# A change to a kernel

A Trainium2 kernel in raw Bass. Each change is traced through the code before it is run; then its result is given, and at the end why.

## The kernel

This version passes the check below. Parts that the changes do not touch are left out, as marked.

~~~python
from contextlib import ExitStack
import numpy as np
import concourse.bass as bass
from concourse import mybir
F32 = mybir.dt.float32
I32 = mybir.dt.int32
U32 = mybir.dt.uint32
BF16 = mybir.dt.bfloat16
F16 = mybir.dt.float16
ALU = mybir.AluOpType
ACT = mybir.ActivationFunctionType
AX_X = mybir.AxisListType.X
P = 128
B, S, D = 4, 256, 256
CTX = 128
T = B * S
TILES = T // P
# ... lines 18 to 22 left out
TWO_PI = 2.0 * np.pi
SIN_SCALE = float(np.float32(TWO_PI * (1 - 2e-7)))
ROUND = 1.5 * 2.0 ** 23
N_STATE, D_CONV, DT_RANK = 16, 4, 8
X_DBL = DT_RANK + 2 * N_STATE
MX_BLOCK, FP8_MAX = 32, 448.0
STAGE_SEMS = 64
class Order:
    def __init__(self, sem):
        self.sem, self.made, self.turn = sem, 0, None
    def mark(self, ins):
        self.made += 1
        ins.then_inc(self.sem, 1)
    def wait(self, eng):
        eng.wait_ge(self.sem, self.made if self.turn is None else self.turn + self.made)
    def link(self, eng, ins):
        self.mark(ins)
        self.wait(eng)
class Machine:
# ... lines 42 to 51 left out
        self.psum = ctx.enter_context(nc.psum_tensor("psum", [P, 4 * PAIR], F32))
# ... lines 53 to 64 left out
    def sb(self, name, shape, dt=F32):
        return self.ctx.enter_context(self.nc.sbuf_tensor(name, shape, dt))
    def sem(self, name):
# ... lines 68 to 70 left out
        assert self.stage_sems <= STAGE_SEMS
        return self.ctx.enter_context(self.nc.semaphore(name, num=self.first_stage_sem + self.stage_sems - 1))
    def pair(self, i, rows=P):
        return self.psum[0:rows, i * PAIR:(i + 1) * PAIR]
    def weight(self, group, name, shape):
# ... lines 76 to 92 left out
def norm_vector(m, dve, n, meanwhile=None):
    nc, o = m.nc, m.dve_order
    for half in range(2):
        tiles = range(half * TILES // 2, (half + 1) * TILES // 2)
        for t in tiles:
            o.mark(nc.vector.bn_stats(m.stats[:, t, :], m.resid[:, t, :]))
        for t in tiles:
            dve.wait_ge(o.sem, o.made - len(tiles) + 1 + t - tiles[0])
# ... lines 101 to 104 left out
    for t in range(TILES):
        if t % (TILES // 2) == 0:
            dve.wait_ge(m.rstd_ready, 2 * n + 1 + t // (TILES // 2))
        nc.vector.tensor_scalar(m.h[:, t, :], m.resid[:, t, :], m.moments[:, t, 0:1], m.rstd[:, 1, t:t + 1],
                                ALU.subtract, ALU.mult).then_inc(m.h_ready, 1)
# ... lines 110 to 112 left out
        tiles = slice(half * TILES // 2, (half + 1) * TILES // 2)
# ... lines 114 to 144 left out
    def pair(self, name, rows=P):
# ... lines 146 to 155 left out
def project(m, pe, jobs, name, w, rhs, chunks, rows=P, turn=None):
# ... lines 157 to 192 left out
def linear_attention(m, n, j):
# ... lines 194 to 199 left out
    sums = [m.sb(f"l0_sum{i}", [P, T]) for i in range(2)]
# ... lines 201 to 203 left out
    with nc.Block(name="l0_attn") as block:
# ... lines 205 to 223 left out
        def _(act):
            norm_scalar(m, act, j)
            for c in range(KD):
                for i, x in enumerate("qk"):
# ... lines 228 to 231 left out
                    nc.scalar.activation(e[i][:], jobs.pair(name), ACT.Exp).then_inc(phi_in, 1)
                    nc.scalar.activation(r[i][:], jobs.pair(name), ACT.Relu).then_inc(jobs.empty(name), 1)
        @block.vector
        def _(dve):
# ... lines 236 to 238 left out
            for c in range(KD):
# ... lines 240 to 243 left out
                o.wait(dve)
# ... lines 245 to 251 left out
                o.wait(dve)
                for i in range(2):
                    o.mark(nc.vector.tensor_tensor(sums[i][:], e[0][:], sums[i][:], ALU.mult))
                o.wait(dve)
# ... lines 256 to 259 left out
def state_space(m, layer, n):
# ... lines 261 to 271 left out
    two = m.sb(g + "two", [P, 1])
# ... lines 273 to 278 left out
    SLOTS = 4
    bc = [m.sb(g + f"bc{i}", [P, 2, T]) for i in range(SLOTS)]
    scratch = nc.dram_tensor(g + "scratch", (X_DBL, T), F32).ap()
# ... lines 282 to 290 left out
    with nc.Block(name=g + "block") as block:
        @block.sync
        def _(sp):
# ... lines 294 to 296 left out
            rows = scratch[DT_RANK:X_DBL, :].rearrange("(a n) t -> n a t", n=N_STATE)
            for s in range(SLOTS):
                sp.dma_start(bc[s][:], rows[s].partition_broadcast(P)).then_inc(bc_in[s], 16)
            with sp.Fori(1, GROUPS) as i:
                for s in range(SLOTS):
                    sp.wait_ge(read_ready, (i * SLOTS + s - SLOTS + 2) * KD)
                    src = rows[bass.ds(i * SLOTS + s, 1)].rearrange("o a t -> (o a) t")
                    sp.dma_start(bc[s][:], src.partition_broadcast(P)).then_inc(bc_in[s], 16)
        @block.gpsimd
        def _(pool):
# ... lines 307 to 314 left out
            o.wait(pool)
# ... lines 316 to 329 left out
        def _(pe):
# ... lines 331 to 369 left out
            for q in range(2):
                for b in range(2 * q, 2 * q + 2):
                    for lh in range(2):
                        for c in range(KD):
                            at = q * PAIR + (2 * (b % 2) + lh) * D + c * P
                            src = conv[:, c, b * S + lh * P:b * S + (lh + 1) * P]
# ... lines 376 to 378 left out
        def _(act):
# ... lines 380 to 399 left out
            m.act_order.wait(act)
            for c in range(KD):
                nc.scalar.activation(t_sq[:, c, :], t_sq[:, c, :], ACT.Exp, scale=-1.0).then_inc(act_dt, 1)
# ... lines 403 to 415 left out
        def _(dve):
            o = m.dve_order
            dve.sem_inc(scanned, KD)
            dve.sem_inc(read_ready, KD)
# ... lines 420 to 444 left out
            dve.sem_inc(summed, KD)
# ... lines 446 to 472 left out
    times(p, 2.0, relu, ALU.mult, ALU.add, out=delta).then_inc(delta_ready, 1)
ROUTED_BY = 9
GROUP = 4
# ... lines 476 to 484 left out
def experts(m, n, j, tag, routed, top, rows, chunks, ahead, shared=0, normalize=False, floor=None):
    nc = m.nc
    E = routed
    R = routed + (1 if shared else 0)
    K = top
    F = rows * chunks
    PAD = 8 - top
    BLOCKS = -(-((K * T + E * (P - 1)) // P) // GROUP) * GROUP
    GROUPS = BLOCKS // GROUP
# ... lines 494 to 500 stand in the diff
    combine = sb(tag + "combine", [P, TILES, E])
    probs = sb(tag + "probs", [P, TILES, routed + PAD])
# ... lines 503 to 524 stand in the diff
    block16, lane16 = (sb(tag + s, [P, K, TILES], F16) for s in ("block16", "lane16"))
    number16 = sb(tag + "number16", [P, TILES], F16)
    lane_hot = ring("lane_hot", [P, P, TILES], 2, F16)
    block_hot = ring("block_hot", [P, BLOCKS, TILES], 2, F16)
    token_of = sb(tag + "token_of", [P, BLOCKS + 2], U32)
    token_now = ring("token_now", [P, 2], 2, U32)
    open_gate = sb(tag + "open_gate", [P, TILES]) if shared else None
    shared_y = ring("shared_y", [P, D], 2) if shared else None
    up = ring("up", [P, F], 2) if shared else None
# ... lines 534 to 536 left out
    w_down = sb(tag + "w_down", [rows, ahead, chunks, D])
    place = lambda b: b & (ahead - 1)
    shared_place = lambda e: ahead - shared + e
    silu = ring("silu", [P, F], 2)
    gated = ring("gated", [P, F], 2)
    gatedT = ring("gatedT", [rows, chunks, P], 2)
# ... lines 543 to 546 left out
    y_rows = nc.dram_tensor(tag + "y_rows", (BLOCKS * P, D), F32).ap()
    y_groups = y_rows.rearrange("(g b p) d -> g b p d", b=GROUP, p=P)
    bank = lambda i: m.psum[:, i * 512:(i + 1) * 512]
    logits = bank(4)[:, 0:TILES * R].rearrange("p (t e) -> p t e", e=R)
    rank = bank(5)[:, 0:TILES * E]
    counts = bank(6)[:, 0:E]
    owner_row = bank(6)[:, 0:P]
    table = bank(4)[:, 0:BLOCKS]
    xT_ps = [bank(i)[:, 0:D].rearrange("p (k t) -> p k t", t=P) for i in (0, 1)]
    in_ps = [bank(i)[:, 0:2 * F] for i in (2, 3)]
    gT_ps = [bank(i)[0:rows, 0:chunks * P].rearrange("p (c t) -> p c t", t=P) for i in (4, 5)]
    y_ps = [bank(i)[:, 0:D] for i in (6, 7)]
    (routed_ready, less_max, exps, shared_ready, goes_ready, counted, owner_ready, owners_filled, lists_ready,
     lanes_ready, tokens_ready, tabled, table_ready, h_stored, token_ready, x_turned, xT_ready,
     in_done, silu_done, gate_done, g_turned, gT_ready, down_done, y_ready, filled, may_gather, may_load,
     accumulated) = (
        sem(s) for s in ("logits", "less_max", "exps", "shared", "goes", "counted", "owner", "owners_filled",
                         "lists", "lanes", "tokens", "tabled", "table", "h_stored", "token", "x_turned",
                         "xT", "in_done", "silu", "gate", "g_turned", "gT", "down_done", "y", "filled",
                         "may_gather", "may_load", "accumulated"))
    in_loaded, down_loaded, y_stored = (
        [sem(f"{s}{i}") for i in range(GROUP)] for s in ("in_loaded", "down_loaded", "y_stored"))
    x_loaded, back_loaded = m.gather_sems[tag]
    UNITS = shared * TILES
    if shared:
        assert shared == GROUP
        s_in_ps = [bank(i)[:, 0:2 * F] for i in (0, 1)]
        s_gT_ps = bank(2)[0:rows, 0:chunks * P].rearrange("p (c t) -> p c t", t=P)
        s_y_ps = [bank(i)[:, 0:D] for i in (3, 7)]
        s_in, s_silu, s_gate, s_turned, s_gT, s_down, s_weighed, s_added = (
            sem(s) for s in ("s_in", "s_silu", "s_gate", "s_turned", "s_gT", "s_down", "s_weighed", "s_added"))
    EARLIER = 16 if shared else 0
    def source(name, e):
        return m.dram[tag + name][bass.ds(e, 1)].rearrange("o p x -> (o p) x")
    def shared_tensor(pe, u):
        if u < UNITS:
            t, e = divmod(u, shared)
# ... lines 584 to 591 left out
        if 1 <= u <= UNITS:
# ... lines 593 to 596 left out
            for c in range(chunks):
                ins = nc.tensor.transpose(s_gT_ps[:, c, :], gated[v % 2][:, c * rows:(c + 1) * rows], m.ident[:])
            ins.then_inc(s_turned, 1)
        if u >= 2:
            t, e = divmod(u - 2, shared)
# ... lines 602 to 610 left out
    def shared_scalar(act):
        act.wait_ge(shared_ready, 1)
        for u in range(UNITS + 3):
# ... lines 614 to 624 left out
            if u >= shared and u % shared == 2:
                t = u // shared - 1
                act.wait_ge(s_down, (t + 1) * shared)
# ... lines 628 to 643 left out
    def group_count(eng):
        eng.wait_ge(lists_ready, 2)
        return eng.value_load(more_turns[0:1, 0:1], min_val=0, max_val=GROUPS - FEWEST) + FEWEST
    with nc.Block(name=tag + "block") as block:
        @block.sync
        def _(sp):
            for e in range(shared):
                at = shared_place(e)
                sp.dma_start(w_in[:, at, :, :].rearrange("p c x -> p (c x)"), source("w_in", routed + e)).then_inc(in_loaded[e], 16)
                sp.dma_start(w_down[:, at, :, :].rearrange("p c x -> p (c x)"), source("w_down", routed + e)).then_inc(
                    down_loaded[e], 16)
            def fetch(base, s, first, e):
                for w, name, used, loaded in ((w_in, "w_in", in_done, in_loaded), (w_down, "w_down", down_done, down_loaded)):
                    if first and shared and base + s >= ahead - shared:
                        sp.wait_ge(s_in if w is w_in else s_down, UNITS - shared + s + 1)
                    if not first:
                        sp.wait_ge(used, base + (s - ahead + 1))
                        sp.sem_inc(may_load, 1)
                    if not first or base or shared:
                        sp.wait_ge(loaded[s], base * (16 // GROUP) + (16 if shared else 0))
                    sp.sem_inc(may_load, 1)
# ... lines 665 to 683 left out
        def _(pool):
# ... lines 685 to 692 left out
            def next_tokens(i, s, first):
                half = (s + 1) // 2 % 2
                if half == 0 or not first:
                    for k in range(2):
                        pool.wait_ge(x_loaded[2 * half + k], i * 16 + (16 if half == 0 else 0))
                        pool.sem_inc(may_gather, 1)
                nc.gpsimd.tensor_copy(token_now[half][:], token_of[:, bass.ds(i * GROUP + s + 1, 2)]).then_inc(token_ready, 1)
            def gather(i, s, first):
                pool.wait_ge(token_ready, i * 2 + (1 + (s + 1) // 2 if s % 2 == 0 else (s + 1) // 2))
                pool.sem_inc(may_gather, 1)
                if not first:
                    pool.wait_ge(x_turned, i * GROUP + (s - GROUP + 1))
                    pool.sem_inc(may_gather, 1)
# ... lines 706 to 715 left out
            for s in range(GROUP):
                pool.wait_ge(y_stored[s], groups * 16 + 16)
                pool.sem_inc(may_gather, 1)
            for q in range(K * TILES):
                t, c = divmod(q, K)
                if q >= BACKS:
                    pool.wait_ge(accumulated, q - BACKS + 1)
# ... lines 723 to 726 left out
        def _(pe):
            norm_tensor(m, pe, n)
            m.wait_weights(pe, tag)
            for t in range(TILES):
                if t % 4 == 0:
                    wait_hT(m, pe, j, half=t // 4)
                for k in range(KD):
                    ins = nc.tensor.matmul(logits[:, t, :], lhsT=m.hT[:, k, t * P:(t + 1) * P], rhs=router[:, k, :],
                                           start=(k == 0), stop=(k == KD - 1))
            ins.then_inc(routed_ready, 1)
# ... lines 737 to 753 stand in the diff
                    ins = nc.tensor.matmul(table, lhsT=lane_hot[c % 2][:, :, t], rhs=block_hot[c % 2][:, :, t],
                                           start=(c + t == 0), stop=(c == K - 1 and t == TILES - 1))
                ins.then_inc(tabled, 1)
# ... lines 757 to 763 stand in the diff
                    list_tokens(u - ROUTED_BY - 14)
            if shared:
# ... lines 766 to 773 stand in the diff
            def step(base, s, first, last):
                turn = lambda d: base * (16 // GROUP) + ((s - d) // GROUP + 1) * 16 + (EARLIER if d else 0)
                if not last:
                    pe.wait_ge(x_loaded[s % GROUP], turn(0))
                    if not first or s >= 2:
                        pe.wait_ge(xT_ready, base + (s - 1))
                    for k in range(KD):
                        ins = nc.tensor.transpose(xT_ps[s % 2][:, k, :], x[s % GROUP][:, k * P:(k + 1) * P], m.ident[:])
# ... lines 782 to 792 left out
                if (not first or s >= 2) and (not last or s < 2):
# ... lines 794 to 797 left out
                    for c in range(chunks):
                        ins = nc.tensor.transpose(gT_ps[d % 2][:, c, :], gated[d % 2][:, c * rows:(c + 1) * rows],
                                                  m.ident[:])
# ... lines 801 to 808 left out
                        ins = nc.tensor.matmul(y_ps[d % 2], lhsT=gatedT[d % 2][:, c, :], rhs=w_down[:, bass.ds(place(base + d), 1), c, :].rearrange("p o x -> p (o x)"),
                                               start=(c == 0), stop=(c == chunks - 1))
                    ins.then_inc(down_done, 1)
            by_steps(pe, groups, step, 3)
        @block.scalar
        def _(act):
# ... lines 815 to 826 stand in the diff
            act.wait_ge(filled, (GROUPS - FEWEST) * 16)
            def step(base, s, first, last):
                if not last:
                    act.wait_ge(x_turned, base + (s + 1))
                    if not first or s >= 2:
                        act.wait_ge(in_done, base + (s - 1))
# ... lines 833 to 839 left out
                if not first:
                    d = s - 4
                    act.wait_ge(y_ready, base + (d + 2))
                    dst = y_rows.rearrange("(b p) d -> b p d", p=P)[bass.ds(base + d, 1)].rearrange("o p d -> (o p) d")
                    act.dma_start(dst, y[d % GROUP][:]).then_inc(y_stored[d % GROUP], 16)
            by_steps(act, groups, step, 4)
# ... lines 846 to 928 stand in the diff
            o.mark(nc.vector.tensor_copy(block16[:], block_of[:]))
            o.link(dve, nc.vector.scalar_tensor_tensor(out=lane16[:], in0=block_of[:], scalar=-float(P), in1=slot[:],
                                                       op0=ALU.mult, op1=ALU.add))
            for c in range(K):
                if c >= 2:
                    dve.wait_ge(tabled, c - 1)
                o.mark(nc.vector.tensor_tensor(block_hot[c % 2][:], counting[:, 0:BLOCKS, :],
                                               block16[:, c, :].unsqueeze(1).to_broadcast([P, BLOCKS, TILES]), ALU.is_equal))
                nc.vector.tensor_tensor(lane_hot[c % 2][:], counting[:], lane16[:, c, :].unsqueeze(1).to_broadcast([P, P, TILES]),
                                        ALU.is_equal).then_inc(lanes_ready, 1)
                dve.wait_ge(o.sem, o.made)
# ... lines 940 to 948 stand in the diff
                if (not first or s >= 2) and (not last or s < 2):
                    d = s - 2
                    dve.wait_ge(g_turned, base + (d + 1))
                    if not first or d >= 2:
                        dve.wait_ge(down_done, base + (d - 1))
                    nc.vector.tensor_copy(gatedT[d % 2][:], gT_ps[d % 2]).then_inc(gT_ready, 1)
# ... lines 955 to 966 left out
                    nc.vector.tensor_copy(y[d % GROUP][:], y_ps[d % 2]).then_inc(y_ready, 1)
            by_steps(dve, groups, step, 3)
            if normalize:
                o.link(dve, nc.vector.tensor_reduce(row[:], combine[:, :, 0:routed], AX_X, ALU.add))
                if floor is not None:
                    o.link(dve, nc.vector.tensor_scalar(row[:], row[:], floor, None, ALU.max))
# ... lines 973 to 979 stand in the diff
                if c:
                    dve.wait_ge(accumulated, q)
                nc.vector.scalar_tensor_tensor(
                    out=m.resid[:, t, :], in0=back[q % BACKS], scalar=weight[:, c, t:t + 1], in1=m.resid[:, t, :],
                    op0=ALU.mult, op1=ALU.add).then_inc(accumulated, 1)
def rotate(m, dve, jobs, name, swapped, cos, sin, tmp, out, bias=(None, None)):
    nc, o = m.nc, m.dve_order
    for x, table, t, b in ((name, cos, tmp[0], bias[0]), (swapped, sin, tmp[1], bias[1])):
        jobs.wait_filled(dve, x)
        src = jobs.pair(x).rearrange("p (b s) -> p b s", s=S)
        if b is None:
            ins = nc.vector.tensor_tensor(t, src, table, ALU.mult)
        else:
            ins = nc.vector.scalar_tensor_tensor(out=t, in0=src, scalar=b, in1=table, op0=ALU.add, op1=ALU.mult)
# ... lines 994 to 996 left out
class Attention:
    LAG = 16
    BLOCK = 8
# ... lines 1000 to 1003 left out
    ONES = float(np.array([0x3F803F80], np.uint32).view(np.float32)[0])
    def __init__(self, m, tag, heads, causal):
# ... lines 1006 to 1010 left out
        self.rows = len(self.Q_PARTS) * self.hd
        self.sides = 2 if self.rows + 3 <= 64 else 1
        self.tiles = heads // self.sides
        self.per = self.BLOCK // self.sides
# ... lines 1015 to 1018 left out
        sb, sem = m.sb, lambda s: m.sem(tag + s)
# ... lines 1020 to 1034 left out
        self.ident = sb(tag + "ident", [P, P], BF16)
        if causal:
            self.after = sb(tag + "after", [P, P], BF16)
        (self.rot_ready, self.high, self.residue_ready, self.middle, self.split, self.ones_ready, self.v_ones,
         self.v_ready, self.ident_ready, self.turn_filled, self.turn_emptied, self.neg_ready, self.scored, self.exp_done,
         self.mixed_filled, self.mixed_ready, self.inv_ready,
         self.whole_ready) = (
            sem(s) for s in ("rot_ready", "high", "residue", "middle", "split", "ones", "v_ones", "v_ready", "ident",
# ... lines 1043 to 1048 left out
        self.slots = [x for s in range(self.n + 40) for x in self.slots_of(s)]
    def slots_of(self, s):
        n, blocks = self.n, self.n // self.BLOCK
# ... lines 1052 to 1062 left out
    def slot(self, kind, i):
# ... lines 1064 to 1078 left out
    def rest_vector(self, dve, i, scale):
# ... lines 1080 to 1083 left out
        nc.vector.scalar_tensor_tensor(out=self.residue[i % 2], in0=x, scalar=scale, in1=parts[:, 0, :], op0=ALU.mult,
                                       op1=ALU.subtract).then_inc(self.residue_ready, 1)
    def low(self, eng, ops, i, made):
        parts = self.parts[i]
        eng.wait_ge(self.middle, i + 1)
        ops.tensor_tensor(parts[:, 2, :], self.residue[i % 2], parts[:, 1, :], ALU.subtract).then_inc(made, 1)
    def load(self, eng, span, i, part):
# ... lines 1091 to 1093 left out
        for r, at in enumerate((self.Q_PARTS, self.K_PARTS)[x]):
            if at == part:
                rows = slice(base + r * self.hd, base + (r + 1) * self.hd)
                loaded = self.loaded[span] if span else self.first_loaded[c]
                eng.dma_start(self.packed["qk"[x]][rows, tile:tile + self.hpc, cols], self.parts[i][:, part, cols]).then_inc(
                    loaded, 16)
    def sync(self, sp):
        for span in range(len(self.SPANS)):
            for i, (x, c) in enumerate(self.order):
# ... lines 1103 to 1105 left out
                made = ((self.high, i + 1), (self.middle, i + 1), (self.last_split, 1) if last else (self.split, i + 1))
                for part in range(3):
                    if span == 0:
                        sp.wait_ge(*made[part])
                    self.load(sp, span, i, part)
    def gpsimd(self, pool, n, meanwhile):
# ... lines 1112 to 1117 left out
        for k in range(self.n // self.BLOCK):
# ... lines 1119 to 1123 left out
            else:
                pool.wait_ge(self.turn_emptied, self.slot("max", k * self.BLOCK + self.BLOCK - 1) + 1)
            if k >= 2:
                pool.wait_ge(self.turn_filled, self.slot("neg", k - 2) + 1)
            x = neg[:, 0:2, :].rearrange("p q (h c) -> p q c h", c=self.sides)
            rest = self.neg_rest[:].rearrange("p q (c h) -> p q c h", c=self.sides)
# ... lines 1130 to 1132 left out
            nc.gpsimd.tensor_tensor(parts[:, :, :, 2, :], rest, parts[:, :, :, 1, :], ALU.subtract).then_inc(self.neg_ready, 1)
            pool.wait_ge(self.neg_ready, k + 1)
            b, _, tile, _ = self.head(k * self.BLOCK)
            pool.wait_ge(self.turn_emptied, self.slot("neg", k) + 1)
            for c in range(self.sides):
                rows = self.neg_rows[k % 2][c * 3 * self.per:(c + 1) * 3 * self.per, :]
                dst = self.packed["q"][64 * c + self.rows:64 * c + self.rows + 3, tile:tile + self.per, b * S:(b + 1) * S]
                pool.dma_start(dst, rows).then_inc(self.neg_loaded[k % 2], 16)
    def tensor(self, pe, before_last):
# ... lines 1142 to 1216 left out
        def back(k):
            pe.wait_ge(self.mixed_ready, 2 * k + 2)
            out = room("out", k)
            for qt in range(2):
                for half in range(2):
                    at = qt * S + half * P
                    src = self.mixed[(2 * k + half) % 4][:, qt * P:(qt + 1) * P]
                    ins = nc.tensor.transpose(out[:, at:at + P], src, m.ident[:])
            ins.then_inc(self.turn_filled, 1)
        def features(b):
            pe.wait_ge(self.turn_emptied, self.slot("out", (b + 1) * self.heads // self.BLOCK - 1) + 1)
# ... lines 1228 to 1249 left out
    def scalar(self, act):
        nc, n = self.m.nc, self.n
        for s in range(n + 40):
            i = s - self.LAG
            if 0 <= i < n:
# ... lines 1255 to 1257 left out
                nc.scalar.activation(self.prob[i % 8][:, 0:self.keys], self.bank(3 + i % 3)[:, 0:self.keys],
                                     ACT.Exp).then_inc(self.exp_done, 1)
            quad = (s - 24) // 4
            if s % 4 == 0 and 0 <= quad < n // self.QUAD:
                act.wait_ge(self.mixed_filled, quad + 1)
                if quad >= 4:
                    act.wait_ge(self.turn_filled, self.slot("out", (quad - 4) // 2) + 1)
                nc.scalar.activation(self.mixed[quad % 4], self.bank(6 + quad % 2)[:, 0:S],
                                     ACT.Copy).then_inc(self.mixed_ready, 1)
    def vector(self, dve, before_last):
        nc, n, hd = self.m.nc, self.n, self.hd
        last = ("outT", B - 1)
        for s in range(n + 40):
            for kind, i in self.slots_of(s):
# ... lines 1272 to 1287 left out
                elif kind == "out":
                    src = bank.rearrange("p (q h w) -> p q h w", q=2, w=32)
                    if i:
                        dve.wait_ge(self.turn_emptied, self.slot("out", i - 1) + 1)
                    nc.vector.reciprocal(self.inv[:], src[:, :, :, hd]).then_inc(self.inv_ready, 1)
                    dve.wait_ge(self.inv_ready, i + 1)
                    b, h = divmod(i * self.BLOCK, self.heads)
                    dst = self.out[:, 2 * b:2 * b + 2, h * hd:(h + self.BLOCK) * hd].rearrange("p q (h d) -> p q h d", d=hd)
                    ins = nc.vector.tensor_tensor(dst, src[:, :, :, 0:hd],
                                                  self.inv[:].unsqueeze(3).to_broadcast([P, 2, self.BLOCK, hd]), ALU.mult)
                else:
                    dst = self.m.hT[:, :, i * S:(i + 1) * S]
# ... lines 1300 to 1305 left out
def softmax_attention(m, n, j, tag, heads, causal):
# ... lines 1307 to 1315 left out
    ends = Jobs(m, tag + "end", 2, [("out0", "vector"), ("out1", "vector")])
    own = a.tmp if self_attn else [m.sb(tag + f"tmp{i}", [P, T])[:] for i in range(2)]
# ... lines 1318 to 1320 left out
    else:
        turns = [m.sb(tag + f"turns{i}", [P, T]) for i in range(2)]
# ... lines 1323 to 1325 left out
        angle_filled, turns_ready, table_ready, biased = (m.sem(tag + s) for s in ("angle", "turns", "table", "biased"))
    with nc.Block(name=tag + "block") as block:
# ... lines 1328 to 1341 left out
        def _(pe):
# ... lines 1343 to 1362 left out
            src = m.hT if self_attn else m.ctxT[:].unsqueeze(1)
# ... lines 1364 to 1367 left out
            def out(name, batches):
                pe.wait_ge(a.turn_emptied, a.slot("outT", batches - 1) + 1)
# ... lines 1370 to 1378 left out
        def _(act):
            if not self_attn:
                act.wait_ge(turns_ready, 2)
                for i in range(2):
                    nc.scalar.activation(turns[i][:], turns[i][:], ACT.Sin, scale=SIN_SCALE).then_inc(table_ready, 1)
# ... lines 1384 to 1387 left out
            for q in range(2):
                name = f"v{q}"
                jobs.wait_filled(act, name)
                src = jobs.pair(name).rearrange("p (t h d) -> p t h d", t=4, d=a.hd)
                dst = a.v[:, 4 * q:4 * q + 4, 0:a.width].rearrange("p t (h w) -> p t h w", w=a.stride)[:, :, :, 0:a.hd]
                nc.scalar.activation(dst, src, ACT.Copy).then_inc(jobs.empty(name), 1)
            act.wait_ge(jobs.emptied["scalar"], 2)
            act.sem_inc(a.v_ready, 2)
            a.scalar(act)
        @block.vector
        def _(dve):
            o = m.dve_order
            def angles():
# ... lines 1401 to 1403 left out
                o.wait(dve)
                for i in range(2):
                    o.mark(nc.vector.tensor_scalar(whole[i], turns[i][:], ROUND, -ROUND, ALU.add, ALU.add))
                o.wait(dve)
                for i in range(2):
                    nc.vector.tensor_tensor(turns[i][:], turns[i][:], whole[i], ALU.subtract).then_inc(turns_ready, 1)
# ... lines 1410 to 1413 left out
            nc.vector.tensor_copy(a.ident[:], m.ident[:]).then_inc(a.ident_ready, 1)
            if not self_attn:
                dve.wait_ge(table_ready, 2)
            def turn(i):
# ... lines 1418 to 1421 left out
                dve.sem_inc(a.rot_ready, 1)
# ... lines 1423 to 1430 left out
            def add(name):
                q = ends.at(name)
                ends.wait_filled(dve, name)
                r = m.resid[:, 4 * q:4 * q + 4, :]
                nc.vector.tensor_tensor(r, ends.pair(name).rearrange("p (t d) -> p t d", d=D), r,
                                        ALU.add).then_inc(ends.empty(name), 1)
# ... lines 1437 to 1442 left out
def feature_attention(m, n, j):
# ... lines 1444 to 1446 left out
    HPC, HD = 8, 16
# ... lines 1448 to 1460 left out
    weight = [m.pair(3)[:, 0:HPC * HPC].rearrange("p (k q) -> p k q", q=HPC), m.sb(tag + "weight1", [P, HPC, HPC])[:]]
# ... lines 1462 to 1477 left out
    scratch = nc.dram_tensor(tag + "scratch", (B, 2 * HPC, S, HD), F32).ap()
    with nc.Block(name=tag + "block") as block:
        @block.sync
        def _(sp):
            for t in range(TILES):
                sp.wait_ge(att_done, 2 * t + 2)
                dst = scratch[t // 2, :, t % 2 * P:(t % 2 + 1) * P, :].rearrange("h s d -> s h d")
                sp.dma_start(dst, att[:, t, :].rearrange("p (h d) -> p h d", d=HD)).then_inc(stored[t // 2], 16)
            rows = scratch.rearrange("b h (s r) d -> b (h s) (r d)", r=HD).rearrange("b (q p) f -> b p q f", p=P)
# ... lines 1487 to 1556 left out
        def _(dve):
# ... lines 1558 to 1574 left out
            flat = norm[:].rearrange("p a t h -> p (a t h)")
# ... lines 1576 to 1620 left out
    sums = m.sb(tag + "sums", [P, TILES])
# ... lines 1622 to 1744 left out
def mx_scale(ops, x, scale):
    n = x.shape[-1] // MX_BLOCK
    blocks = x.rearrange("p (b e) -> p b e", e=MX_BLOCK)
    return ops.tensor_tensor(blocks, blocks, scale.unsqueeze(2).to_broadcast([P, n, MX_BLOCK]), ALU.mult)
def mx_round(m, eng, ops, o, x, work, scale, inv, scaled=True):
    nc = m.nc
    blocks = lambda a: a.rearrange("p (b e) -> p b e", e=MX_BLOCK)
    n = x.shape[-1] // MX_BLOCK
    spread = lambda a: a.unsqueeze(2).to_broadcast([P, n, MX_BLOCK])
    o.link(eng, nc.vector.tensor_reduce(scale, blocks(x), AX_X, ALU.max, apply_absolute_value=True))
# ... lines 1755 to 1760 left out
    ins = ops.tensor_tensor(x, x, work, ALU.subtract)
# ... lines 1762 to 1765 left out
def mx_feed_forward(m, n, j):
# ... lines 1767 to 1769 left out
    INNER = 1024
# ... lines 1771 to 1787 left out
    with nc.Block(name=tag + "block") as block:
# ... lines 1789 to 1799 left out
        def _(pe):
            def turn_weight(i):
# ... lines 1802 to 1805 left out
                for k in range(2):
                    for f in range(KI):
                        if x == "down":
                            chunk, part = 4 * k + f // 2, f % 2
                            src = natural[x][:, part * INNER + chunk * P:part * INNER + (chunk + 1) * P]
                        else:
                            src = natural[x][:, f * D + k * P:f * D + (k + 1) * P]
# ... lines 1813 to 1860 left out
        def _(act):
            def copy_weight(i):
                for k in range(2):
                    act.wait_ge(w_turned, 2 * i + k + 1)
                    dst = (gateT[:, k, :], upT[:, k, :],
# ... lines 1866 to 1926 left out
    m.ident = m.w["ident"]
# ... lines 1928 to 2014 left out
def constants():
# ... lines 2016 to 2035 left out
    same = (f[:, None] // 16 == f[None, :] // 16).astype(np.float32)
# ... lines 2037 to 2040 left out
    turns = freq[which] / TWO_PI * np.where(by_feature % 2, 1, -1)
# ... lines 2042 to 2063 left out
    both = lambda a, order: rows_to_chunks(np.concatenate([a, a[:, order]], axis=1))
# ... lines 2065 to 2130 left out
~~~

## The check

Each version is built for the chip and then run in the instruction-level simulator with its race detector on. The run must end, and the outputs must be finite and agree with the reference within bounds. A version can fail by a data race, a semaphore race, a deadlock, NaN or inf, wrong values, a read of memory that it has not written, or a refusal by the build. The simulator fills memory that was never written with NaN and refuses most reads of bytes that still belong to an earlier tile.

## Change 1, to the kernel above

~~~diff
--- before.py
+++ after.py
@@ -494,7 +494,9 @@
     OWN = E if E <= ahead else E - GROUP
     RUNNING = max(OWN, ahead)
     FEWEST = max(K * T // P, E, RUNNING + GROUP) // GROUP
-    GONE = -2.0
+    GONE, NONE = -3e38, -2e38
+    CHOSEN = float(1 << 14)
+    assert (BLOCKS + TILES) * P < CHOSEN
     sb, sem = m.sb, lambda s: m.sem(tag + s)
     router, iota, token = m.w[tag + "router"], m.w["iota"], m.w["token"]
     ring = lambda name, shape, count, dt=F32: [sb(tag + f"{name}{i}", shape, dt) for i in range(count)]
@@ -503,22 +505,19 @@
     rest = sb(tag + "rest", [P, TILES, routed + PAD])
     best = sb(tag + "best", [P, TILES, 8])
     row = sb(tag + "row", [P, TILES])
-    goes = sb(tag + "goes", [P, TILES, E])
-    before = sb(tag + "before", [P, TILES + 1, E])
-    number = sb(tag + "number", [P, TILES, E])
+    goes = sb(tag + "goes", [P, TILES, E], BF16)
+    marked = sb(tag + "marked", [P, TILES, E])
+    tops = sb(tag + "tops", [P, TILES, 8])
+    earlier16, ones16, owners_diag = (sb(tag + s, [P, P], BF16) for s in ("earlier16", "ones16", "owners_diag"))
     slots = sb(tag + "slots", [P, TILES, E])
     picked = [sb(tag + f"picked{i}", [P, TILES, E]) for i in range(2)]
-    over = sb(tag + "over", [P, E, TILES])
     blocks, ends, starts = (sb(tag + s, [P, E]) for s in ("blocks", "ends", "starts"))
-    limits = sb(tag + "limits", [P, TILES])
-    earlier = sb(tag + "earlier", [P, TILES])
     turns = sb(tag + "turns", [P, GROUPS])
     slot, weight, block_of = (sb(tag + s, [P, K, TILES]) for s in ("slot", "weight", "block_of"))
     slot_index = sb(tag + "slot_index", [P, K, TILES], U32)
     own = sb(tag + "own", [P, 1])
     first_slots = sb(tag + "first_slots", [P, E])
     owner, groups_f = sb(tag + "owner", [P, 1]), sb(tag + "groups_f", [P, 1])
-    owners_diag = sb(tag + "owners_diag", [P, P])
     owners = sb(tag + "owners", [1, P], I32)
     more_turns = sb(tag + "more_turns", [1, 1], I32)
     counting = sb(tag + "counting", [P, P, TILES], F16)
@@ -737,17 +736,23 @@
             m.wait_weights(pe, "routing")
             def count():
                 pe.wait_ge(goes_ready, 1)
-                nc.tensor.matmul(rank, lhsT=m.w["earlier"][:], rhs=goes[:].rearrange("p t e -> p (t e)"),
-                                 start=True, stop=False)
-                nc.tensor.matmul(rank, lhsT=m.w["ones"][:], rhs=before[:, 0:TILES, :].rearrange("p t e -> p (t e)"),
-                                 start=False, stop=True)
-                nc.tensor.matmul(counts, lhsT=m.w["ones"][:], rhs=before[:, TILES, :], start=True,
-                                 stop=True).then_inc(counted, 1)
+                for t in range(TILES):
+                    ins = nc.tensor.matmul(counts, lhsT=ones16[:], rhs=goes[:, t, :], start=(t == 0), stop=(t == TILES - 1))
+                ins.then_inc(counted, 1)
+                same = lambda rows, **flags: nc.tensor.matmul(rank, lhsT=earlier16[rows, :],
+                                                              rhs=goes[rows, :, :].rearrange("p t e -> p (t e)"), **flags)
+                same(slice(0, P // 2), start=True, stop=False)
+                for t in range(TILES - 1):
+                    nc.tensor.matmul(rank[:, (t + 1) * E:].rearrange("p (t e) -> p t e", e=E), lhsT=ones16[:],
+                                     rhs=goes[:, t, :].unsqueeze(1).to_broadcast([P, TILES - 1 - t, E]), start=False, stop=False)
+                same(slice(P // 2, P), start=False, stop=True).then_inc(counted, 1)
             def list_owners():
                 pe.wait_ge(owner_ready, 1)
-                nc.tensor.matmul(owner_row, lhsT=m.w["ones"][:], rhs=owners_diag[:], start=True,
+                nc.tensor.matmul(owner_row, lhsT=ones16[:], rhs=owners_diag[:], start=True,
                                  stop=True).then_inc(owners_filled, 1)
             def list_tokens(c):
+                if shared and c == 0:
+                    pe.wait_ge(shared_ready, 1)
                 pe.wait_ge(lanes_ready, c + 1)
                 pe.wait_ge(tokens_ready, c + 1)
                 for t in range(TILES):
@@ -757,7 +762,7 @@
             for u in range(UNITS + 2 if shared else 0):
                 if u == ROUTED_BY:
                     count()
-                if u == ROUTED_BY + 4:
+                if u == ROUTED_BY + 15:
                     list_owners()
                 shared_tensor(pe, u)
                 if ROUTED_BY + 14 <= u < ROUTED_BY + 14 + K:
@@ -766,8 +771,9 @@
                 pe.wait_ge(s_weighed, TILES)
             else:
                 count()
+                list_tokens(0)
                 list_owners()
-                for c in range(K):
+                for c in range(1, K):
                     list_tokens(c)
             groups = group_count(pe)
             pe.wait_ge(table_ready, 1)
@@ -815,12 +821,13 @@
             norm_scalar(m, act, j)
             act.wait_ge(m.h_ready, TILES * (n + 1))
             act.dma_start(h_rows.rearrange("(t p) d -> p t d", p=P), m.h[:]).then_inc(h_stored, 16)
-            act.wait_ge(less_max, 1)
-            nc.scalar.activation(probs[:, :, 0:routed], probs[:, :, 0:routed], ACT.Exp).then_inc(exps, 1)
             if shared:
+                act.wait_ge(routed_ready, 1)
                 gate = logits[:, :, routed:R].rearrange("p t o -> p (t o)")
                 nc.scalar.activation(open_gate[:], gate, ACT.Sigmoid).then_inc(shared_ready, 1)
                 shared_scalar(act)
+            act.wait_ge(less_max, 1)
+            nc.scalar.activation(probs[:, :, 0:routed], probs[:, :, 0:routed], ACT.Exp).then_inc(exps, 1)
             for s in range(GROUP):
                 act.sem_inc(y_stored[s], 16)
             groups = group_count(act)
@@ -846,83 +853,54 @@
         @block.vector
         def _(dve):
             o = m.dve_order
-            def pick(src, dst):
-                for c in range(K):
-                    o.mark(nc.vector.scalar_tensor_tensor(out=picked[c % 2][:], in0=number[:], scalar=float(c + 1),
-                                                          in1=src[:], op0=ALU.is_equal, op1=ALU.mult))
-                    if c:
-                        dve.wait_ge(o.sem, o.made - 1)
-                        o.mark(nc.vector.tensor_reduce(dst[:, c - 1, :], picked[(c - 1) % 2][:], AX_X, ALU.add))
-                        o.wait(dve)
-                o.wait(dve)
-                o.link(dve, nc.vector.tensor_reduce(dst[:, K - 1, :], picked[(K - 1) % 2][:], AX_X, ALU.add))
             norm_vector(m, dve, n)
             m.wait_weights(dve, "routing")
             m.wait_weights(dve, "consts")
-            o.mark(nc.vector.memset(probs[:, :, routed:], -1.0))
-            o.mark(nc.vector.memset(before[:, 0, :], 0.0))
+            o.mark(nc.vector.memset(probs[:, :, routed:], NONE))
             o.mark(nc.vector.memset(token_of[:, BLOCKS:], 0.0))
             o.mark(nc.vector.tensor_copy(counting[:], iota[:].unsqueeze(2).to_broadcast([P, P, TILES])))
             o.mark(nc.vector.tensor_copy(number16[:], token[:]))
-            o.mark(nc.vector.tensor_scalar(limits[:], iota[:, 0:TILES], 1.0, float(P), ALU.add, ALU.mult))
+            o.mark(nc.vector.tensor_copy(earlier16[:], m.w["earlier"][:]))
+            o.mark(nc.vector.tensor_copy(ones16[:], m.w["ones"][:]))
             o.mark(nc.vector.tensor_scalar(first_slots[:], iota[:, 0:E], float(P), None, ALU.mult))
             o.mark(nc.vector.scalar_tensor_tensor(out=own[:], in0=token[:, 0:1], scalar=float(E), in1=token[:, 0:1],
                                                   op0=ALU.is_lt, op1=ALU.mult))
-            o.mark(nc.vector.tensor_scalar(earlier[:], iota[:, 0:TILES], float(K), None, ALU.mult))
             o.mark(nc.vector.tensor_scalar(turns[:], iota[:, 0:GROUPS], float(GROUP), None, ALU.mult))
             dve.wait_ge(routed_ready, 1)
-            o.link(dve, nc.vector.tensor_reduce(row[:], logits[:, :, 0:routed], AX_X, ALU.max))
-            nc.vector.tensor_tensor(probs[:, :, 0:routed], logits[:, :, 0:routed],
-                                    row[:].unsqueeze(2).to_broadcast([P, TILES, routed]), ALU.subtract).then_inc(less_max, 1)
-            dve.wait_ge(exps, 1)
-            o.link(dve, nc.vector.tensor_reduce(row[:], probs[:, :, 0:routed], AX_X, ALU.add))
-            o.link(dve, nc.vector.reciprocal(row[:], row[:]))
-            o.link(dve, nc.vector.tensor_tensor(probs[:, :, 0:routed], probs[:, :, 0:routed],
-                                                row[:].unsqueeze(2).to_broadcast([P, TILES, routed]), ALU.mult))
+            o.link(dve, nc.vector.tensor_copy(probs[:, :, 0:routed], logits[:, :, 0:routed]))
             for t in range(TILES):
                 o.mark(nc.vector.max(best[:, t, :], probs[:, t, :]))
             o.wait(dve)
-            o.link(dve, nc.vector.memset(best[:, :, top:], -1.0))
+            o.mark(nc.vector.tensor_copy(row[:], best[:, :, 0]))
+            o.link(dve, nc.vector.memset(best[:, :, top:], NONE))
             for t in range(TILES):
                 o.mark(nc.vector.match_replace(out=rest[:, t, :], in_to_replace=best[:, t, :], in_values=probs[:, t, :],
                                                imm_value=GONE))
             o.wait(dve)
-            o.link(dve, nc.vector.tensor_scalar(goes[:, :, 0:routed], rest[:, :, 0:routed], GONE, None, ALU.is_equal))
-            for t in range(TILES):
-                o.link(dve, nc.vector.tensor_tensor(before[:, t + 1, :], before[:, t, :], goes[:, t, :], ALU.add))
-            dve.sem_inc(goes_ready, 1)
-            o.link(dve, nc.vector.tensor_tensor(combine[:, :, 0:routed], probs[:, :, 0:routed], goes[:, :, 0:routed],
-                                                ALU.mult))
-            flat = lambda a: a[:].rearrange("p t e -> p (t e)")
-            o.link(dve, nc.vector.tensor_tensor_scan(flat(number), flat(goes), flat(goes), 0.0, ALU.add, ALU.max))
-            o.link(dve, nc.vector.tensor_tensor(number[:], number[:], earlier[:].unsqueeze(2).to_broadcast([P, TILES, E]),
-                                                ALU.subtract))
-            o.link(dve, nc.vector.tensor_tensor(number[:], number[:], goes[:], ALU.mult))
+            nc.vector.tensor_scalar(goes[:], rest[:, :, 0:routed], GONE, None, ALU.is_equal).then_inc(goes_ready, 1)
+            dve.wait_ge(goes_ready, 1)
+            o.mark(nc.vector.scalar_tensor_tensor(out=marked[:], in0=goes[:], scalar=CHOSEN,
+                                                  in1=first_slots[:].unsqueeze(1).to_broadcast([P, TILES, E]),
+                                                  op0=ALU.mult, op1=ALU.add))
             dve.wait_ge(counted, 1)
-            o.link(dve, nc.vector.tensor_tensor(over[:], counts.unsqueeze(2).to_broadcast([P, E, TILES]),
-                                                limits[:].unsqueeze(1).to_broadcast([P, E, TILES]), ALU.is_gt))
-            o.link(dve, nc.vector.tensor_reduce(blocks[:], over[:], AX_X, ALU.add))
+            o.link(dve, nc.vector.tensor_scalar(blocks[:], counts, 1.0 / P, -(P + 1) / (2.0 * P), ALU.mult, ALU.add))
+            o.link(dve, nc.vector.tensor_scalar(blocks[:], blocks[:], ROUND, None, ALU.add))
+            o.link(dve, nc.vector.tensor_scalar(blocks[:], blocks[:], ROUND, 0.0, ALU.subtract, ALU.max))
             o.link(dve, nc.vector.tensor_tensor_scan(ends[:], blocks[:], blocks[:], float(E), ALU.add, ALU.max))
-            o.link(dve, nc.vector.tensor_scalar(starts[:], ends[:], token[:, 0:1], None, ALU.is_le))
-            o.link(dve, nc.vector.tensor_reduce(owner[:], starts[:], AX_X, ALU.add))
-            o.link(dve, nc.vector.tensor_scalar(owner[:], owner[:], own[:, 0:1], float(E - 1), ALU.add, ALU.min))
-            nc.vector.tensor_scalar(owners_diag[:], m.ident[:], owner[:, 0:1], None, ALU.mult).then_inc(owner_ready, 1)
-            o.link(dve, nc.vector.tensor_scalar(turns[:], turns[:], ends[:, E - 1:E], None, ALU.is_lt))
-            o.link(dve, nc.vector.tensor_reduce(groups_f[:], turns[:], AX_X, ALU.add))
-            o.link(dve, nc.vector.tensor_scalar(more_turns[:, 0:1], groups_f[0:1, :], float(FEWEST), 0.0, ALU.subtract, ALU.max))
-            dve.sem_inc(lists_ready, 1)
-            dve.wait_ge(owners_filled, 1)
-            nc.vector.tensor_copy(owners[:], owner_row[0:1, :]).then_inc(lists_ready, 1)
             o.link(dve, nc.vector.tensor_tensor(starts[:], ends[:], blocks[:], ALU.subtract))
             o.link(dve, nc.vector.tensor_tensor(starts[:], starts[:], iota[:, 0:E], ALU.subtract))
             o.link(dve, nc.vector.tensor_scalar(starts[:], starts[:], 1.0, float(P), ALU.subtract, ALU.mult))
+            dve.wait_ge(counted, 2)
             ranks = rank.rearrange("p (t e) -> p t e", e=E)
-            o.mark(nc.vector.tensor_tensor(slots[:], ranks, first_slots[:].unsqueeze(1).to_broadcast([P, TILES, E]), ALU.add))
+            o.mark(nc.vector.tensor_tensor(slots[:], ranks, marked[:], ALU.add))
             o.link(dve, nc.vector.scalar_tensor_tensor(out=picked[0][:], in0=ranks, scalar=float(P - 1),
                                                        in1=starts[:].unsqueeze(1).to_broadcast([P, TILES, E]),
                                                        op0=ALU.is_gt, op1=ALU.mult))
             o.link(dve, nc.vector.tensor_tensor(slots[:], slots[:], picked[0][:], ALU.add))
-            pick(slots, slot)
+            for t in range(TILES):
+                o.mark(nc.vector.max(tops[:, t, :], slots[:, t, :]))
+            o.wait(dve)
+            o.link(dve, nc.vector.tensor_scalar(slot[:], tops[:, :, 0:K].rearrange("p t k -> p k t"), CHOSEN, None, ALU.subtract))
             o.link(dve, nc.vector.tensor_scalar(block_of[:], slot[:], 1.0 / P, -(P - 1) / (2.0 * P), ALU.mult, ALU.add))
             o.link(dve, nc.vector.tensor_scalar(block_of[:], block_of[:], ROUND, None, ALU.add))
             o.link(dve, nc.vector.tensor_scalar(block_of[:], block_of[:], ROUND, None, ALU.subtract))
@@ -940,9 +918,28 @@
                 nc.vector.tensor_tensor(block_hot[c % 2][:], block_hot[c % 2][:],
                                         number16[:].unsqueeze(1).to_broadcast([P, BLOCKS, TILES]), ALU.mult).then_inc(
                                             tokens_ready, 1)
+                if c == 0:
+                    o.link(dve, nc.vector.tensor_scalar(starts[:], ends[:], token[:, 0:1], None, ALU.is_le))
+                    o.link(dve, nc.vector.tensor_reduce(owner[:], starts[:], AX_X, ALU.add))
+                    o.link(dve, nc.vector.tensor_scalar(owner[:], owner[:], own[:, 0:1], float(E - 1), ALU.add, ALU.min))
+                    nc.vector.tensor_scalar(owners_diag[:], m.ident[:], owner[:, 0:1], None, ALU.mult).then_inc(owner_ready, 1)
+                    o.link(dve, nc.vector.tensor_scalar(turns[:], turns[:], ends[:, E - 1:E], None, ALU.is_lt))
+                    o.link(dve, nc.vector.tensor_reduce(groups_f[:], turns[:], AX_X, ALU.add))
+                    nc.vector.tensor_scalar(more_turns[:, 0:1], groups_f[0:1, :], float(FEWEST), 0.0, ALU.subtract,
+                                            ALU.max).then_inc(lists_ready, 1)
+            dve.wait_ge(owners_filled, 1)
+            nc.vector.tensor_copy(owners[:], owner_row[0:1, :]).then_inc(lists_ready, 1)
             dve.wait_ge(tabled, K)
             nc.vector.tensor_copy(token_of[:, 0:BLOCKS], table).then_inc(table_ready, 1)
             o.link(dve, nc.vector.tensor_copy(slot_index[:], slot[:]))
+            nc.vector.tensor_tensor(probs[:, :, 0:routed], probs[:, :, 0:routed],
+                                    row[:].unsqueeze(2).to_broadcast([P, TILES, routed]), ALU.subtract).then_inc(less_max, 1)
+            dve.wait_ge(exps, 1)
+            o.link(dve, nc.vector.tensor_reduce(row[:], probs[:, :, 0:routed], AX_X, ALU.add))
+            o.link(dve, nc.vector.reciprocal(row[:], row[:]))
+            o.link(dve, nc.vector.tensor_tensor(probs[:, :, 0:routed], probs[:, :, 0:routed],
+                                                row[:].unsqueeze(2).to_broadcast([P, TILES, routed]), ALU.mult))
+            o.link(dve, nc.vector.tensor_tensor(combine[:], probs[:, :, 0:routed], goes[:], ALU.mult))
             groups = group_count(dve)
             dve.sem_inc(y_ready, 1)
             def step(base, s, first, last):
@@ -973,7 +970,12 @@
                 o.link(dve, nc.vector.reciprocal(row[:], row[:]))
                 o.link(dve, nc.vector.tensor_tensor(combine[:, :, 0:routed], combine[:, :, 0:routed],
                                                     row[:].unsqueeze(2).to_broadcast([P, TILES, routed]), ALU.mult))
-            pick(combine, weight)
+            for c in range(K):
+                place_of = tops[:, :, c:c + 1].to_broadcast([P, TILES, E])
+                o.link(dve, nc.vector.tensor_tensor(picked[c % 2][:], slots[:], place_of, ALU.is_equal))
+                o.link(dve, nc.vector.tensor_tensor(picked[c % 2][:], picked[c % 2][:], combine[:], ALU.mult))
+                o.mark(nc.vector.tensor_reduce(weight[:, c, :], picked[c % 2][:], AX_X, ALU.add))
+            o.wait(dve)
             for q in range(K * TILES):
                 t, c = divmod(q, K)
                 dve.wait_ge(back_loaded[q % BACKS], q // BACKS * 16 + 16)
~~~

### Trace

1. The diff, hunk by hunk.
 - Constants: `GONE, NONE = -3e38, -2e38`, `CHOSEN = 16384`, and an assert on BLOCKS.
 - Buffers: `goes` becomes BF16. `marked`, `tops`, `earlier16`, `ones16` and a bf16 `owners_diag` are added. `before`, `number`, `over`, `limits` and `earlier` go.
 - PE: `count()` is rewritten into banks 6 (`counts`) and 5 (`rank`), and `counted` now reaches 2. `list_owners` moves to u = 24, or after `list_tokens(0)` when nothing is shared. `list_tokens(0)` gains a wait on `shared_ready`.
 - ScalarE: the Sigmoid on bank 4 and `shared_scalar` move ahead of the `less_max` wait and Exp.
 - VectorE: top-k works on raw logits. Slots come from `max`, the owner work moves inside the c = 0 trip, and softmax moves after `table_ready`.
 - VectorE tail: `weight` comes from equality with `tops`.

2. Top-k. `probs` receives logits by `o.link(... tensor_copy ...)`, and its 8−top pads are NONE. `best[:, :, top:]` is set to NONE, so `match_replace` turns the top entries and the pads into GONE. `goes` reads only `rest[:, :, 0:routed]`, so it marks exactly top entries. Both sentinels fit fp32. `row` copies `best[:, :, 0]` while the memset touches columns from top upward, so they are disjoint. Softmax preserves order, so the choice matches apart from rounding ties.

3. Who writes the new bf16 operands before PE reads them? `earlier16` and `ones16` are `o.mark`ed copies, and the next `o.link` waits for all of `o.made`. The `goes` instruction is issued after that and increments `goes_ready`, on which `count()` waits. DVE itself waits `goes_ready` before `marked`. The later `o.link` on `blocks` covers `marked` before `slots` reads it.

4. `count()`, run by hand. `counts`: eight matmuls over t = 0..7, start at 0 and stop at 7, bank 6, then `counted` = 1. `rank`: partitions 0..63 of `earlier16` with start over all TILES·E columns, then t = 0 adds tile 0 to tiles 1..7, t = 6 adds tile 6 to tile 7, and partitions 64..127 close the group. Each column gets the within-tile exclusive count plus all earlier tiles. The start clears bits once and writes every column, so later partial writes add. The two half-row matmuls are different row tiles in one bank, which the Trainium skill's PSUM page says software must keep from simultaneous access. Are they simultaneous? Seven full-height matmuls lie between them on PE, using every row group, and the TensorE page has matmuls complete in program order. The operands are bf16 on both sides, and 0/1 values are exact.

5. Bank sharing on 5 and 6. DVE reads `counts` in bank 6 while PE writes bank 5. DVE waits `counted` 2 before touching `rank`. `owner_row` reuses bank 6 only after `owner_ready`, later than the linked `blocks`. The shared phase uses banks 0, 1, 2, 3 and 7.

6. Block arithmetic. The old value was the number of (t+1)·128 below count. The new one: count 0 gives −0.504, rounds to −1, clamps to 0; 1 gives −0.496 → 0; 128 gives 0.496 → 0; 129 gives 0.504 → 1; 1024 gives 7.496 → 7. All agree with the old loop. The ROUND add and subtract stay separate linked instructions, so rounding happens in fp32.

7. Slots. A chosen entry is 16384 + slot and an unchosen one stays below 16384 under the assert. Chosen entries of a token lie in different experts, hence have distinct slots, so `max` gives K distinct values. Subtracting CHOSEN is exact. The order of choices changes, but `weight` uses the same `tops` order through `is_equal`, so slot and weight stay paired. `picked[c % 2]` at c = 2 is rewritten after the c = 1 link, which waited for the c = 0 reduce. E and K are not printed; bank 5 limits E to 64, and the assert's value and the eight-wide `max` depend on those arguments.

8. Owner chain and deadlock. Unshared PE: `list_tokens(0)`, owners, tokens 1.. . DVE: c = 0 raises `lanes_ready` and `tokens_ready`, then `owner_ready`; c = 1 needs no `tabled`; c = 2 needs `tabled` 1, already issued before owners. `owners_filled` is awaited after the loop. Shared PE: u = 23 lists 0, u = 24 lists owners and then tokens 1, and the loop runs to 33, which holds K up to 11. `starts` is reused at c = 0 after its linked reads. Owner numbers up to 63 are exact in bf16. No cycle appears in this part.

9. ScalarE order. `shared_scalar` now precedes Exp. Does DVE need `exps` before PE can advance? DVE waits `exps` only after `tabled` K and `table_ready`, so PE's u loop no longer depends on Exp. ScalarE then waits `less_max`, which DVE raises before `group_count(dve)`. `lists_ready` reaches 2 earlier from DVE and PE, without Exp. `row` is rewritten after `exps`, which implies the subtract finished.

10. Bank 4. Formerly `less_max` ordered DVE's logits reads before ScalarE's gate read. Now both wait `routed_ready` 1: DVE `tensor_copy(probs..., logits...)` and ScalarE Sigmoid on `logits[:, :, routed:R]`. The columns are disjoint and both are reads, so no bytes are in conflict. The PSUM page says ScalarE-read with VectorE-read on one bank and quadrant still raises a collision on silicon. Nothing printed orders the pair. The check runs the simulator's race detector; whether it counts two reads of one bank is not shown. Values in the simulator would be right either way.

11. The write that follows in bank 4: `table`. PE now waits `shared_ready` at c = 0, closing it against the Sigmoid, and `lanes_ready` closes it against DVE's copy.

12. Tail. `combine` covers all E columns, from bf16 `goes` and fp32 `probs`. `more_turns` increments `lists_ready` on completion, and `owners` adds the second. Space shrinks overall.

13. Weighing: arithmetic, ordering and semaphores close. The riskiest access is the pair of bank-4 reads in step 10, disjoint reads that no write joins until `pe.wait_ge(shared_ready, 1)`. A detector that flags read pairs would give a data race; otherwise a pass is expected.

Verdict before the run: it passes the check (chance of passing: 68 in 100).

### Result

The version failed with a data race.

~~~text
PsumBankConflict: PSUM bank conflict (core 0): PE WRITE(psum) and the earlier PE WRITE(psum) both use PSUM bank 5, partitions 0-31, and nothing orders them: the earlier instruction is PE instruction #193 and engine PE is only synchronized with PE instructions through #184. PSUM collision: two Tensor Engine matmuls from different row tiles (stationary operands at SBUF partitions 0 and 64, tiling mode 64x128) write the same PSUM bank quadrant (partitions 0-127 and 0-127) without ordering. The PE array runs different row tiles of one tiling mode concurrently; on trn2 this is NRT error 1004 (PSUM_COLLISION) at 4 or more fp32 columns per matmul and silently wrong sums at 1-2 columns.
Prior Instruction I-1623 :  PE Matmult out=[dt.float32@psum_set+2560:[[4096, 128], [1, 128]]] in=[dt.bfloat16@l0f_goes_set:[[128, 64], [1, 128]], dt.bfloat16@l0f_earlier16_set:[[128, 64], [1, 128]]] start_tensor_calc=True stop_tensor_calc=False tile_size=(64, 128) tile_position=(0, 0) 
Current Instruction I-1631 :  PE Matmult out=[dt.float32@psum_set+2560:[[4096, 128], [1, 128]]] in=[dt.bfloat16@l0f_goes_set+8192:[[128, 64], [1, 128]], dt.bfloat16@l0f_earlier16_set+8192:[[128, 64], [1, 128]]] start_tensor_calc=False stop_tensor_calc=True tile_size=(64, 128) tile_position=(64, 0)  update:S[l0f_counted]++1
~~~

## Trying a fix

Step 4 looked at this pair and dismissed it wrongly. Both records are writes to bank 5: I-1623 is `same(slice(0, P // 2), ...)` at tile position (0, 0), I-1631 is `same(slice(P // 2, P), ...)` at (64, 0). The seven full-height matmuls between them supply no completion wait: PE is synchronized only through #184, while the prior write is #193. Replacing the full-height `earlier` matmul by two halves set it off. PE must wait for the first half to complete before issuing the second. An increment of `counted` there makes 2, so the DVE wait for `rank` becomes 3. This keeps the closing write over all columns. Step 10 holds a related slip: DVE's copy and the Sigmoid read bank 4 unordered, so DVE must wait `shared_ready`.

~~~diff
--- before.py
+++ after.py
@@ -742,8 +742,9 @@
                 same = lambda rows, **flags: nc.tensor.matmul(rank, lhsT=earlier16[rows, :],
                                                               rhs=goes[rows, :, :].rearrange("p t e -> p (t e)"), **flags)
-                same(slice(0, P // 2), start=True, stop=False)
+                same(slice(0, P // 2), start=True, stop=False).then_inc(counted, 1)
                 for t in range(TILES - 1):
                     nc.tensor.matmul(rank[:, (t + 1) * E:].rearrange("p (t e) -> p t e", e=E), lhsT=ones16[:],
                                      rhs=goes[:, t, :].unsqueeze(1).to_broadcast([P, TILES - 1 - t, E]), start=False, stop=False)
+                pe.wait_ge(counted, 2)
                 same(slice(P // 2, P), start=False, stop=True).then_inc(counted, 1)
             def list_owners():
@@ -868,4 +869,6 @@
             o.mark(nc.vector.tensor_scalar(turns[:], iota[:, 0:GROUPS], float(GROUP), None, ALU.mult))
             dve.wait_ge(routed_ready, 1)
+            if shared:
+                dve.wait_ge(shared_ready, 1)
             o.link(dve, nc.vector.tensor_copy(probs[:, :, 0:routed], logits[:, :, 0:routed]))
             for t in range(TILES):
@@ -891,5 +894,5 @@
             o.link(dve, nc.vector.tensor_tensor(starts[:], starts[:], iota[:, 0:E], ALU.subtract))
             o.link(dve, nc.vector.tensor_scalar(starts[:], starts[:], 1.0, float(P), ALU.subtract, ALU.mult))
-            dve.wait_ge(counted, 2)
+            dve.wait_ge(counted, 3)
             ranks = rank.rearrange("p (t e) -> p t e", e=E)
             o.mark(nc.vector.tensor_tensor(slots[:], ranks, marked[:], ALU.add))
~~~

The PE wait puts completion of the first row tile before the second is issued, and the three `counted` increments come from PE in order, so the waits for 1, 2 and 3 each name a fixed point. The Sigmoid needs only `routed_ready`, so DVE's new wait closes no cycle. The remaining risk is a later fault that this stop concealed, in the owner, weighing or unshared paths; the trace of those looks sound. Chance of passing: 79 in 100.

The patched version passed the check.

The run bears out that the bank 5 report goes away once `pe.wait_ge(counted, 2)` waits for the first half's new increment; DVE's wait for 3 only follows that extra increment. The patched version was not run on a chip. The text before the patch calls step 10 a slip, but step 10 was right: it found the unordered reads and named the collision. The patch cures the fault, at the price of PE waiting for its first half before the last matmul. The bank 4 wait drew no report before or after, so it is not proven; it gives up the overlap of DVE's copy with the Sigmoid. One full-height matmul with `earlier16` in place of the two halves would also leave no row tiles.

## Why change 1 failed

The deciding rule is in the PSUM page of the Trainium skill and in the message alike: different row tiles of one tiling mode may not write the same quadrant of one bank without ordering, and by the page software must keep them apart. Before the change, both matmuls into `rank` took all 128 partitions as stationary rows, so there were no row tiles to order.

Whether a chip would collide here is unclear. The page measured the error for row tiles of one tiling mode, and the message gives it for 4 or more columns (here 128). Seven full-array matmuls separate this pair, and whether those hold the second half back on a chip was not run.

The trace in hindsight. Step 4 found the exact pair and the right rule, then closed it with "Seven full-height matmuls lie between them on PE, using every row group, and the TensorE page has matmuls complete in program order". That order was measured on traces, and the same page shows row tiles running concurrently. The PSUM page asks for synchronization by software; looking for a wait between the halves in `count()`, and finding none, would have shown the fault.

Step 10 left open the bank 4 reads: VectorE's copy of logits and ScalarE's Sigmoid both waited only on `routed_ready`. By the PSUM page that read pair can collide on a chip when the two reads overlap in time. The report names only bank 5, so what the checker makes of it is not shown. The patched version orders the pair with `dve.wait_ge(shared_ready, 1)`. Step 13 then ranked bank 4 as the riskiest and let bank 5 go.

Step 12's "Space shrinks overall" was not added up, but it holds for the reported layer: 128 columns over 8 tiles make E 16, and the buffers then lose 2176 bytes per partition and gain 1280.

To carry over. When a change splits a matmul's contraction rows so that stationary operands start at different partitions, check that no two such row tiles of one tiling mode write the same quadrant of one PSUM bank without a wait for the first one's completion or an explicit drain between them; PE program order and full-height matmuls in between did not satisfy the checker.
